# A change to a kernel

A Trainium2 kernel in raw Bass. Each change is traced through the code before it is run; then its result is given, and at the end why.

## The inputs

From the reference program:

~~~python
kernel_name = 'mk_macaron_d1_jaxref_r8_a0e4fb'
~~~

The reference program's inputs, by name, type and shape:

~~~text
L0_attn_x: float32 [8, 512, 128]
L0_attn_wq: float32 [128, 128]
L0_attn_bq: float32 [128]
L0_attn_wk: float32 [128, 128]
L0_attn_bk: float32 [128]
L0_attn_wv: float32 [128, 128]
L0_attn_bv: float32 [128]
L0_attn_wo: float32 [128, 128]
L0_attn_bo: float32 [128]
L0_ffn_W_r: float32 [128, 128]
L0_ffn_W_k: float32 [128, 128]
L0_ffn_W_v: float32 [128, 128]
L0_ffn_mu_r: float32 [128]
L0_ffn_mu_k: float32 [128]
~~~

## The kernel

This version passes the check below. Lines that stand in the diff are not repeated here, as marked.

~~~python
import numpy as np
import concourse.bass as bass
from concourse import mybir
from contextlib import ExitStack
W_R, W_K, W_V, WQ, WK, WV, WO = range(7)
MU_R, MU_K, BQ, BV = range(4)
BK, BO = range(2)
HEADS = 16
LN_EPS = 1e-5
DEN_EPS = 1e-6
def macaron_block(nc: bass.Bass, x: bass.AP, weights: bass.AP, columns: bass.AP, rows: bass.AP, out: bass.AP):
    fp32 = mybir.dt.float32
    bf16 = mybir.dt.bfloat16
    ALU = mybir.AluOpType
    ACT = mybir.ActivationFunctionType
    B, S, D = x.shape
    P = 128
    T = S // P
    DH = D // HEADS
    assert D == P and S == 512
    UNITS = 3 * B
    MV = nc.vector.BN_AGGR_DIM
    def ffn(u):
        return 0 <= u < B or 2 * B <= u < UNITS
    def att(u):
        return B <= u < 2 * B
    def layers(u):
# ... lines 28 to 33 stand in the diff
    with ctx:
        def sb(name, shape, dt=fp32):
            return ctx.enter_context(nc.sbuf_tensor(name, shape, dt))
        def sem(name):
            return ctx.enter_context(nc.semaphore(name))
        X = sb("X", [P, B, T, D])
        W = sb("W", [P, 7, D])
        Wv4 = sb("Wv4", [P, D])
        COL = sb("COL", [P, 4])
        ROW = sb("ROW", [P, 2, D])
        prev_mu = sb("prev_mu", [P, 2])
        bv_heads = sb("bv_heads", [P, D])
        bv_wo = sb("bv_wo", [P, D])
        ident = sb("ident", [P, P])
        head_mask = sb("head_mask", [P, HEADS, DH])
        head_of = sb("head_of", [P, HEADS])
# ... lines 50 to 56 stand in the diff
        stats = ring("stats", 4, [P, T, nc.vector.BN_STATS_DIM])
        mean_var = ring("mean_var", 4, [P, T, MV])
        var_eps = ring("var_eps", 4, [P, T])
        rstd = ring("rstd", 4, [P, T])
        neg_mean = ring("neg_mean", 4, [P, T])
        shift = ring("shift", 4, [P, T])
        xn = ring("xn", 4, [P, T, D])
        xnT = ring("xnT", 3, [P, S])
        xkT = ring("xkT", 2, [P, S])
        xrT = ring("xrT", 2, [P, S])
        kpos = ring("kpos", 2, [P, S])
        kact = ring("kact", 2, [P, S])
        gate = ring("gate", 2, [P, T, D])
        gated = ring("gated", 2, [P, T, D])
        ek = ring("ek", 2, [P, T, D])
        rk = ring("rk", 2, [P, T, D])
        kf = ring("kf", 2, [P, T, D])
        eq = ring("eq", 2, [P, S])
        rq = ring("rq", 2, [P, S])
        qfT = ring("qfT", 2, [P, S])
        gram = ring("gram", 2, [P, D])
        kf2 = ring("kf2", 2, [P, T // 2, D])
        kf1 = ring("kf1", 2, [P, D])
        ksum = ring("ksum", 2, [P, 1])
        ksum_head = ring("ksum_head", 2, [P, HEADS])
        kvT = ring("kvT", 2, [P, D])
        kvo = ring("kvo", 2, [P, D])
        den = ring("den", 2, [P, T, HEADS])
        z = ring("z", 2, [P, T, HEADS])
        z_wide = ring("z_wide", 2, [P, T, HEADS, DH])
        qzT = ring("qzT", 2, [P, S])
        bank = [ctx.enter_context(nc.psum_tensor(f"bank{i}", [P, 512], fp32)) for i in range(8)]
        bank_T = bank[0:2]
        bank_K, bank_R, bank_V = bank[2:4], bank[4:6], bank[6:8]
# ... lines 91 to 97 stand in the diff
        bias_ready = sem("bias_ready")
        bias_step = sem("bias_step")
        setup_done = sem("setup_done")
        stats_done = sem("stats_done")
        mean_var_ready = sem("mean_var_ready")
        var_eps_done = sem("var_eps_done")
        rstd_ready = sem("rstd_ready")
        xn_ready = sem("xn_ready")
        t_ready = sem("t_ready")
        xnT_ready = sem("xnT_ready")
        mu_x_ready = sem("mu_x_ready")
        shift_ready = sem("shift_ready")
        xn_act_ready = sem("xn_act_ready")
        bo_added = sem("bo_added")
        kf2_done = sem("kf2_done")
        kf1_ready = sem("kf1_ready")
        bv_wo_ps_ready = sem("bv_wo_ps_ready")
        bv_wo_ready = sem("bv_wo_ready")
        xk_ready = sem("xk_ready")
        xr_ready = sem("xr_ready")
        k_ready = sem("k_ready")
        r_ready = sem("r_ready")
        kpos_done = sem("kpos_done")
        kact_ready = sem("kact_ready")
        gate_ready = sem("gate_ready")
        v_ready = sem("v_ready")
        gated_ready = sem("gated_ready")
        x_gated = sem("x_gated")
        ak_ready = sem("ak_ready")
        aq_ready = sem("aq_ready")
        ek_ready = sem("ek_ready")
        eq_ready = sem("eq_ready")
        kf_ready = sem("kf_ready")
        qf_ready = sem("qf_ready")
        gram_ps_ready = sem("gram_ps_ready")
        ksum_ps_ready = sem("ksum_ps_ready")
        gram_ready = sem("gram_ready")
        ksum_ready = sem("ksum_ready")
        kvT_ps_ready = sem("kvT_ps_ready")
        kvT_ready = sem("kvT_ready")
        den_ps_ready = sem("den_ps_ready")
        den_done = sem("den_done")
        z_ready = sem("z_ready")
        z_wide_ready = sem("z_wide_ready")
        zT_ready = sem("zT_ready")
        kvo_ps_ready = sem("kvo_ps_ready")
        kvo_ready = sem("kvo_ready")
        qz_ready = sem("qz_ready")
# ... lines 146 to 153 stand in the diff
        @block.sync
        def _(sp):
# ... lines 156 to 162 stand in the diff
        def _(pool):
            nc.gpsimd.memset(ident[:], 0.0).then_inc(pool_step, 1)
            nc.gpsimd.memset(minus_half[:], -0.5).then_inc(pool_step, 1)
# ... lines 166 to 171 stand in the diff
                if u >= 4:
                    pool.wait_ge(xn_act_ready, u - 3)
                nc.gpsimd.tensor_scalar(var_eps[r][:], mean_var[r][:, :, 1], 1.0, LN_EPS, ALU.mult,
                                        ALU.add).then_inc(var_eps_done, 1)
                nc.gpsimd.tensor_scalar(neg_mean[r][:], mean_var[r][:, :, 0], -1.0, 0.0, ALU.mult, ALU.add)
                pool.wait_ge(var_eps_done, u + 1)
# ... lines 178 to 188 stand in the diff
                pool.wait_ge(kf_ready, n)
                if n > 2:
                    pool.wait_ge(ksum_ps_ready, n - 2)
                nc.gpsimd.tensor_tensor(kf2[u % 2][:], k[:, 0:T // 2, :], k[:, T // 2:T, :], ALU.add).then_inc(kf2_done, 1)
# ... lines 193 to 201 stand in the diff
                pool.wait_ge(pool_step, 4)
                for lo in range(2):
                    base, sign = ((0, 1), (DH - 1, -1))[lo]
                    nc.gpsimd.affine_select(out=head_mask[:], in_=head_mask[:], compare_op=ALU.is_ge, fill=0.0,
                                            base=base, pattern=[[-sign * DH, HEADS], [0, DH]],
                                            channel_multiplier=sign).then_inc(masks_made, 1)
                    nc.gpsimd.affine_select(out=head_of[:], in_=head_of[:], compare_op=ALU.is_ge, fill=0.0,
                                            base=base, pattern=[[-sign * DH, HEADS]],
# ... lines 210 to 242 stand in the diff
                    if atts(u) > 3:
                        act.wait_ge(aq_ready, atts(u) - 3)
                    nc.scalar.activation(xnT[u % 3][:], bank_T[u % 2][:], ACT.Copy).then_inc(xnT_ready, 1)
                else:
                    if layers(u) > 2:
                        act.wait_ge(k_ready, layers(u) - 2)
                        act.wait_ge(r_ready, layers(u) - 2)
# ... lines 250 to 267 stand in the diff
                if n > 2:
# ... lines 269 to 274 stand in the diff
                if n > 2:
                    act.wait_ge(kf_ready, n - 2)
# ... lines 277 to 282 stand in the diff
                if n > 2:
# ... lines 284 to 289 stand in the diff
                if n > 2:
                    act.wait_ge(zT_ready, n - 2)
# ... lines 292 to 323 stand in the diff
                    dve.wait_ge(x_loaded[c], 16)
                elif u < 2 * B:
                    dve.wait_ge(x_gated, c + 1)
                else:
                    dve.wait_ge(x_attended, c + 1)
                if u >= 4:
                    dve.wait_ge(shift_ready, u - 3)
# ... lines 331 to 340 stand in the diff
                if u >= 4:
                    dve.wait_ge(t_ready, u - 3)
                    if att(u - 4):
                        dve.wait_ge(gram_ps_ready, atts(u - 4))
                for t in range(T):
                    if t in act_tiles(u):
                        continue
# ... lines 348 to 353 stand in the diff
                prev = bank_T[u % 2][:, 0:S - 1]
                for mixed, m, ready in ((xkT, MU_K, xk_ready), (xrT, MU_R, xr_ready)):
# ... lines 356 to 361 stand in the diff
                dve.wait_ge(gate_ready, n)
                if n > 2:
                    dve.wait_ge(x_gated, n - 2)
# ... lines 365 to 370 stand in the diff
                if n > 2:
                    dve.wait_ge(gram_ps_ready, n - 2)
# ... lines 373 to 400 stand in the diff
                nc.vector.tensor_scalar(den[u % 2][:].rearrange("p t h -> p (t h)"), bank_d[:, 64:64 + T * HEADS],
# ... lines 402 to 472 stand in the diff
                if u >= 2:
                    if ffn(u - 2):
                        pe.wait_ge(xr_ready, layers(u - 2))
                    else:
                        pe.wait_ge(xnT_ready, atts(u - 2))
# ... lines 478 to 486 stand in the diff
                    pe.wait_ge(ek_ready, B)
# ... lines 488 to 493 stand in the diff
                if n > 2:
                    pe.wait_ge(gate_ready, n - 2)
                if u == 2 * B:
                    pe.wait_ge(eq_ready, B)
                if u == 2 * B + 1:
                    pe.wait_ge(qz_ready, B)
                for t in range(T):
# ... lines 501 to 506 stand in the diff
                if n > 2:
# ... lines 508 to 513 stand in the diff
                    pe.wait_ge(x_attended, B)
                for t in range(T):
# ... lines 516 to 521 stand in the diff
                if n == 1:
                    pe.wait_ge(bias_ready, 1)
# ... lines 524 to 534 stand in the diff
                    pe.wait_ge(gate_ready, B - 1)
# ... lines 536 to 541 stand in the diff
                if n == 1:
                    pe.wait_ge(kpos_done, B)
                if n > 1:
                    pe.wait_ge(kvo_ready, n - 1)
                for t in range(T):
# ... lines 547 to 552 stand in the diff
                if n == 1:
                    pe.wait_ge(gated_ready, B - 1)
# ... lines 555 to 564 stand in the diff
                pe.wait_ge(ksum_ready, n)
                for t in range(T):
# ... lines 567 to 572 stand in the diff
                if n == 1:
                    pe.wait_ge(gate_ready, B)
                if n > 1:
                    pe.wait_ge(qz_ready, n - 1)
                for t in range(T):
# ... lines 578 to 587 stand in the diff
                pe.wait_ge(qz_ready, n)
                if n == 1:
                    pe.wait_ge(gated_ready, B)
                if n > 1:
                    pe.wait_ge(x_attended, n - 1)
                for t in range(T):
# ... lines 594 to 627 stand in the diff
    given = {k: np.ascontiguousarray(v) for k, v in inputs.items()}
    arrays = {
        "x": given["L0_attn_x"],
        "weights": np.concatenate([given[f"L0_ffn_{n}"].T for n in ("W_r", "W_k", "W_v")]
                                  + [given[f"L0_attn_{n}"] for n in ("wq", "wk", "wv", "wo")], axis=0),
        "columns": np.stack([given["L0_ffn_mu_r"], given["L0_ffn_mu_k"], given["L0_attn_bq"], given["L0_attn_bv"]],
                            axis=1),
        "rows": np.stack([given["L0_attn_bk"], given["L0_attn_bo"]], axis=0),
    }
    arrays = {k: np.ascontiguousarray(v) for k, v in arrays.items()}
    nc = bacc.Bacc("TRN2", target_bir_lowering=False, num_devices=1)
    args = [nc.dram_tensor(k, v.shape, mybir.dt.from_np(v.dtype), kind="ExternalInput").ap() for k, v in arrays.items()]
    out = nc.dram_tensor("out", arrays["x"].shape, mybir.dt.float32, kind="ExternalOutput").ap()
    macaron_block(nc, *args, out)
    r = run(nc, [arrays], core_ids=[0])
    return r.results[0]["out"]
~~~

## The check

Each version is built for the chip and then run in the instruction-level simulator with its race detector on. The run must end, and the outputs must be finite and agree with the reference within bounds. A version can fail by a data race, a semaphore race, a deadlock, NaN or inf, wrong values, a read of memory that it has not written, or a refusal by the build. The simulator fills memory that was never written with NaN and refuses most reads of bytes that still belong to an earlier tile. The race detector takes semaphore waits and drains, with what follows from them, as order. Queue order serves between TensorE's matmuls and transposes, except in the row-tile case below; on another engine it does not order a compute instruction's write after an earlier compute instruction's read, whatever the distance. It also counts as data races, when nothing orders them, two engines on one PSUM bank and 32-partition quadrant, reads included; two matmuls from different row tiles of one tiling mode into one bank and quadrant; and two Pool instructions in which different Q7 cores both read or both write the same 16 partitions, the cores being counted from each operand's start partition. A wait on an engine's compute instruction covers its earlier compute instructions. Most reads of SBUF or PSUM bytes last written under another tensor's name are refused, padding included.

## Change 1, to the kernel above

~~~diff
--- before.py
+++ after.py
@@ -28,6 +28,10 @@
         return u + 1 if u < B else B if u < 2 * B else u + 1 - B
     def atts(u):
         return min(max(u + 1 - B, 0), B)
+    def of(kind):
+        return lambda stage: lambda u, *rest: stage(u, *rest) if kind(u) else None
+    def unit(u):
+        return 0 <= u < UNITS
     def act_tiles(u):
         return range(1, T) if att(u) else range(2, T)
     ctx = ExitStack()
@@ -50,7 +54,7 @@
         ones = sb("ones", [P, 1])
         minus_half = sb("minus_half", [P, T])
         third = sb("third", [P, P], bf16)
-        bias_k = sb("bias_k", [P, T, D], bf16)
+        bias_k = sb("bias_k", [P, D], bf16)
         part = [sb(f"part{n}", [P, D], bf16 if n < 2 else fp32) for n in range(4)]
         def ring(name, n, shape):
             return [sb(f"{name}{i}", shape) for i in range(n)]
@@ -91,7 +95,10 @@
         bank_k, bank_q, bank_d = bank[2], bank[4], bank[6]
         bank_g, bank_z, bank_o = bank[3], bank[5], bank[7]
         x_loaded = [sem(f"x_loaded{c}") for c in range(B)]
-        consts_loaded = sem("consts_loaded")
+        columns_loaded = sem("columns_loaded")
+        weights_loaded = sem("weights_loaded")
+        rows_loaded = sem("rows_loaded")
+        x_gated_last = sem("x_gated_last")
         id_made = sem("id_made")
         masks_made = sem("masks_made")
         pool_step = sem("pool_step")
@@ -146,8 +153,8 @@
         o_ready = sem("o_ready")
         x_attended = sem("x_attended")
         stored = sem("stored")
-        N_CONST = 3
-        STEPS = range(-4, UNITS + 1)
+        WARM = 50
+        BY_VECTOR = (UNITS - 1,)
         block = ctx.enter_context(nc.Block())
         def tiles(ap):
             return ap.rearrange("(t p) d -> p t d", p=P)
@@ -156,7 +163,10 @@
             for c in range(B):
                 sp.dma_start(X[:, c], tiles(x[c])).then_inc(x_loaded[c], 16)
             for c in range(B):
-                sp.wait_ge(x_gated, B + c + 1)
+                if 2 * B + c in BY_VECTOR:
+                    sp.wait_ge(x_gated_last, 1)
+                else:
+                    sp.wait_ge(x_gated, B + c + 1)
                 sp.dma_start(tiles(out[c]), X[:, c]).then_inc(stored, 16)
             sp.wait_ge(stored, 16 * B)
         @block.gpsimd
@@ -166,6 +176,7 @@
             pool.wait_ge(pool_step, 2)
             nc.gpsimd.affine_select(out=ident[:], in_=ident[:], compare_op=ALU.not_equal, fill=1.0, base=0,
                                     pattern=[[-1, P]], channel_multiplier=1).then_inc(id_made, 1)
+            @of(unit)
             def rstd_of(u):
                 r = u % 4
                 pool.wait_ge(mean_var_ready, u + 1)
@@ -178,11 +189,15 @@
                 nc.gpsimd.tensor_tensor(rstd[r][:], var_eps[r][:], minus_half[:], ALU.pow).then_inc(rstd_ready, 1)
                 pool.wait_ge(rstd_ready, u + 1)
                 nc.gpsimd.tensor_tensor(shift[r][:], neg_mean[r][:], rstd[r][:], ALU.mult).then_inc(shift_ready, 1)
+            @of(att)
             def add_bo(u):
+                if u == B:
+                    pool.wait_ge(rows_loaded, 16)
                 pool.wait_ge(xn_ready, u + 1)
                 pool.wait_ge(xn_act_ready, u + 1)
                 bo = ROW[:, BO, :].unsqueeze(1).to_broadcast([P, T, D])
                 nc.gpsimd.tensor_tensor(X[:, u % B], X[:, u % B], bo, ALU.add).then_inc(bo_added, 1)
+            @of(att)
             def sum_kf(u):
                 n = atts(u)
                 k = kf[u % 2]
@@ -193,9 +208,26 @@
                 pool.wait_ge(kf2_done, n)
                 nc.gpsimd.tensor_tensor(kf1[u % 2][:], kf2[u % 2][:, 0, :], kf2[u % 2][:, 1, :],
                                         ALU.add).then_inc(kf1_ready, 1)
+            @of(lambda u: ffn(u) and u not in BY_VECTOR)
             def add_gated(u):
                 pool.wait_ge(gated_ready, layers(u))
                 nc.gpsimd.tensor_tensor(X[:, u % B], X[:, u % B], gated[u % 2][:], ALU.add).then_inc(x_gated, 1)
+            def split_bk():
+                pool.wait_ge(rows_loaded, 16)
+                a, b, rest, rest2 = part
+                R = ROW[:, BK, :]
+                nc.gpsimd.tensor_copy(a[:], R).then_inc(bias_step, 1)
+                pool.wait_ge(bias_step, 1)
+                nc.gpsimd.tensor_tensor(rest[:], R, a[:], ALU.subtract).then_inc(bias_step, 1)
+                pool.wait_ge(bias_step, 2)
+                nc.gpsimd.tensor_copy(b[:], rest[:]).then_inc(bias_step, 1)
+                pool.wait_ge(bias_step, 3)
+                nc.gpsimd.tensor_tensor(rest2[:], rest[:], b[:], ALU.subtract).then_inc(bias_step, 1)
+                pool.wait_ge(bias_step, 4)
+                for q, p in enumerate((a, b, rest2)):
+                    rows32 = slice(32 * q, 32 * q + 32)
+                    nc.gpsimd.tensor_copy(bias_k[rows32], p[rows32])
+                nc.gpsimd.memset(bias_k[96:128], 0.0).then_inc(bias_ready, 1)
             def masks():
                 nc.gpsimd.memset(head_mask[:], 1.0).then_inc(pool_step, 1)
                 nc.gpsimd.memset(head_of[:], 1.0).then_inc(pool_step, 1)
@@ -210,33 +242,54 @@
                                             channel_multiplier=sign).then_inc(masks_made, 1)
                     pool.wait_ge(masks_made, 2 * lo + 2)
             masks()
-            for s in STEPS:
-                if att(s - 1):
-                    sum_kf(s - 1)
-                if ffn(s - 1):
-                    add_gated(s - 1)
-                if 0 <= s + 4 < UNITS:
-                    rstd_of(s + 4)
-                if s == 0:
-                    pool.wait_ge(consts_loaded, 16 * N_CONST)
-                if att(s + 2):
-                    add_bo(s + 2)
+            rstd_of(0)
+            rstd_of(1)
+            rstd_of(2)
+            rstd_of(3)
+            split_bk()
+            rstd_of(4)
+            rstd_of(5)
+            rstd_of(6)
+            for s in range(2, 8):
+                add_gated(s - 2)
+                rstd_of(s + 5)
+            for s in range(8, 16):
+                sum_kf(s - 1)
+                add_gated(s - 2)
+                rstd_of(s + 5)
+                add_bo(s - 1)
+            sum_kf(15)
+            rstd_of(21)
+            add_bo(15)
+            rstd_of(22)
+            for s in range(18, 22):
+                add_gated(s - 2)
+                rstd_of(s + 5)
+            add_gated(20)
+            add_gated(21)
+            add_gated(22)
         @block.scalar
         def _(act):
-            act.dma_start(COL[:], columns).then_inc(consts_loaded, 16)
-            act.dma_start(W[:], weights.rearrange("(i p) d -> p i d", p=P)).then_inc(consts_loaded, 16)
-            act.dma_start(ROW[:], rows.partition_broadcast(P)).then_inc(consts_loaded, 16)
-            def normalize(u):
-                r, c = u % 4, u % B
-                act.wait_ge(shift_ready, u + 1)
-                if u >= 4:
-                    act.wait_ge(t_ready, u - 3)
-                    if att(u - 4):
-                        act.wait_ge(gram_ps_ready, atts(u - 4))
-                for t in act_tiles(u):
-                    last = nc.scalar.activation(xn[r][:, t, :], X[:, c, t, :], ACT.Identity,
-                                                bias=shift[r][:, t:t + 1], scale=rstd[r][:, t:t + 1])
-                last.then_inc(xn_act_ready, 1)
+            act.dma_start(COL[:], columns).then_inc(columns_loaded, 16)
+            act.dma_start(W[:], weights.rearrange("(i p) d -> p i d", p=P)).then_inc(weights_loaded, 16)
+            act.dma_start(ROW[:], rows.partition_broadcast(P)).then_inc(rows_loaded, 16)
+            @of(unit)
+            def normalize(u, n):
+                r, c, mine = u % 4, u % B, act_tiles(u)
+                if n >= len(mine):
+                    return
+                if n == 0:
+                    act.wait_ge(shift_ready, u + 1)
+                    if u >= 4:
+                        act.wait_ge(t_ready, u - 3)
+                        if att(u - 4):
+                            act.wait_ge(gram_ps_ready, atts(u - 4))
+                t = mine[n]
+                done = nc.scalar.activation(xn[r][:, t, :], X[:, c, t, :], ACT.Identity,
+                                            bias=shift[r][:, t:t + 1], scale=rstd[r][:, t:t + 1])
+                if t == T - 1:
+                    done.then_inc(xn_act_ready, 1)
+            @of(unit)
             def take_xnT(u):
                 act.wait_ge(t_ready, u + 1)
                 if att(u):
@@ -250,18 +303,21 @@
                     nc.scalar.activation(xkT[u % 2][:], bank_T[u % 2][:], ACT.Copy, scale=COL[:, MU_K:MU_K + 1])
                     nc.scalar.activation(xrT[u % 2][:], bank_T[u % 2][:], ACT.Copy,
                                          scale=COL[:, MU_R:MU_R + 1]).then_inc(mu_x_ready, 1)
+            @of(ffn)
             def relu_k(u):
                 n = layers(u)
                 act.wait_ge(k_ready, n)
                 if n > 2:
                     act.wait_ge(kact_ready, n - 2)
                 nc.scalar.activation(kpos[u % 2][:], bank_K[u % 2][:], ACT.Relu).then_inc(kpos_done, 1)
+            @of(ffn)
             def square_k(u):
                 n = layers(u)
                 act.wait_ge(kpos_done, n)
                 if n > 2:
                     act.wait_ge(v_ready, n - 2)
                 nc.scalar.activation(kact[u % 2][:], kpos[u % 2][:], ACT.Square).then_inc(kact_ready, 1)
+            @of(ffn)
             def gate_of(u):
                 n = layers(u)
                 act.wait_ge(r_ready, n)
@@ -269,6 +325,7 @@
                     act.wait_ge(gated_ready, n - 2)
                 nc.scalar.activation(gate[u % 2][:].rearrange("p t d -> p (t d)"), bank_R[u % 2][:], ACT.Tanh,
                                      scale=0.5).then_inc(gate_ready, 1)
+            @of(att)
             def features_k(u):
                 n = atts(u)
                 act.wait_ge(ak_ready, n)
@@ -277,6 +334,7 @@
                 flat = [r[u % 2][:].rearrange("p t d -> p (t d)") for r in (ek, rk)]
                 nc.scalar.activation(flat[0], bank_k[:], ACT.Exp)
                 nc.scalar.activation(flat[1], bank_k[:], ACT.Relu).then_inc(ek_ready, 1)
+            @of(att)
             def features_q(u):
                 n = atts(u)
                 act.wait_ge(aq_ready, n)
@@ -284,6 +342,7 @@
                     act.wait_ge(qf_ready, n - 2)
                 nc.scalar.activation(eq[u % 2][:], bank_q[:], ACT.Exp, bias=COL[:, BQ:BQ + 1])
                 nc.scalar.activation(rq[u % 2][:], bank_q[:], ACT.Relu, bias=COL[:, BQ:BQ + 1]).then_inc(eq_ready, 1)
+            @of(att)
             def widen_z(u):
                 n = atts(u)
                 act.wait_ge(z_ready, n)
@@ -292,32 +351,80 @@
                 nc.scalar.activation(z_wide[u % 2][:].rearrange("p t h e -> p (t h) e"),
                                      z[u % 2][:].rearrange("p t h -> p (t h)").unsqueeze(2).to_broadcast([P, T * HEADS, DH]),
                                      ACT.Copy).then_inc(z_wide_ready, 1)
+            @of(att)
             def take_gram(u):
                 n = atts(u)
                 act.wait_ge(gram_ps_ready, n)
                 nc.scalar.activation(gram[u % 2][:], bank_g[:, 0:D], ACT.Copy).then_inc(gram_ready, 1)
-            for s in STEPS:
-                if s == -2:
-                    act.wait_ge(consts_loaded, 16 * N_CONST)
-                if ffn(s):
-                    relu_k(s)
-                    square_k(s)
-                    gate_of(s)
-                if att(s):
-                    features_k(s)
-                    features_q(s)
-                if 0 <= s + 2 < UNITS:
-                    take_xnT(s + 2)
-                if att(s):
-                    take_gram(s)
-                if att(s - 1):
-                    widen_z(s - 1)
-                if 0 <= s + 3 < UNITS:
-                    normalize(s + 3)
+            normalize(0, 0)
+            normalize(0, 1)
+            normalize(1, 0)
+            normalize(1, 1)
+            take_xnT(0)
+            normalize(2, 0)
+            normalize(2, 1)
+            take_xnT(1)
+            normalize(3, 0)
+            relu_k(0)
+            normalize(3, 1)
+            square_k(0)
+            gate_of(0)
+            take_xnT(2)
+            normalize(4, 0)
+            relu_k(1)
+            normalize(4, 1)
+            square_k(1)
+            gate_of(1)
+            take_xnT(3)
+            for s in range(2, 8):
+                normalize(s + 3, 0)
+                relu_k(s)
+                normalize(s + 3, 1)
+                normalize(s + 3, 2)
+                square_k(s)
+                gate_of(s)
+                take_xnT(s + 2)
+            for s in range(8, 16):
+                normalize(s + 3, 0)
+                normalize(s + 3, 1)
+                normalize(s + 3, 2)
+                features_k(s)
+                features_q(s)
+                widen_z(s - 1)
+                take_xnT(s + 2)
+                take_gram(s)
+            normalize(19, 0)
+            relu_k(16)
+            normalize(19, 1)
+            square_k(16)
+            gate_of(16)
+            widen_z(15)
+            take_xnT(18)
+            normalize(20, 0)
+            relu_k(17)
+            normalize(20, 1)
+            square_k(17)
+            gate_of(17)
+            take_xnT(19)
+            for s in range(18, 22):
+                normalize(s + 3, 0)
+                relu_k(s)
+                normalize(s + 3, 1)
+                normalize(s + 3, 2)
+                square_k(s)
+                gate_of(s)
+                take_xnT(s + 2)
+            relu_k(22)
+            square_k(22)
+            gate_of(22)
+            relu_k(23)
+            square_k(23)
+            gate_of(23)
         @block.vector
         def _(dve):
             nc.vector.memset(ones[:], 1.0)
             nc.vector.memset(third[:], 1.0 / 32).then_inc(setup_done, 1)
+            @of(unit)
             def stats_of(u):
                 r, c = u % 4, u % B
                 if u < B:
@@ -331,10 +438,14 @@
                 for t in range(T):
                     last = nc.vector.bn_stats(stats[r][:, t, :], X[:, c, t, :])
                 last.then_inc(stats_done, 1)
+            @of(unit)
+            def gather_stats(u):
+                r = u % 4
                 dve.wait_ge(stats_done, u + 1)
                 for t in range(T):
                     last = nc.vector.bn_aggr(mean_var[r][:, t, :], stats[r][:, t, :])
                 last.then_inc(mean_var_ready, 1)
+            @of(unit)
             def normalize(u):
                 r, c = u % 4, u % B
                 dve.wait_ge(rstd_ready, u + 1)
@@ -348,6 +459,7 @@
                     last = nc.vector.tensor_scalar(xn[r][:, t, :], X[:, c, t, :], mean_var[r][:, t, 0:1],
                                                    rstd[r][:, t:t + 1], ALU.subtract, ALU.mult)
                 last.then_inc(xn_ready, 1)
+            @of(ffn)
             def mix(u):
                 n = layers(u)
                 dve.wait_ge(mu_x_ready, n)
@@ -356,6 +468,7 @@
                     rest = mixed[u % 2][:, 1:S]
                     nc.vector.scalar_tensor_tensor(out=rest, in0=prev, scalar=prev_mu[:, m:m + 1], in1=rest,
                                                    op0=ALU.mult, op1=ALU.add).then_inc(ready, 1)
+            @of(ffn)
             def gate_values(u):
                 n = layers(u)
                 dve.wait_ge(v_ready, n)
@@ -365,6 +478,7 @@
                 nc.vector.scalar_tensor_tensor(out=gated[u % 2][:].rearrange("p t d -> p (t d)"),
                                                in0=gate[u % 2][:].rearrange("p t d -> p (t d)"), scalar=1.0,
                                                in1=bank_V[u % 2][:], op0=ALU.add, op1=ALU.mult).then_inc(gated_ready, 1)
+            @of(att)
             def features_k(u):
                 n = atts(u)
                 dve.wait_ge(ek_ready, n)
@@ -373,28 +487,33 @@
                     dve.wait_ge(kf2_done, n - 2)
                 nc.vector.scalar_tensor_tensor(out=kf[u % 2][:], in0=ek[u % 2][:], scalar=1.0, in1=rk[u % 2][:],
                                                op0=ALU.min, op1=ALU.add).then_inc(kf_ready, 1)
+            @of(att)
             def features_q(u):
                 n = atts(u)
                 dve.wait_ge(eq_ready, n)
                 nc.vector.scalar_tensor_tensor(out=qfT[u % 2][:], in0=eq[u % 2][:], scalar=1.0, in1=rq[u % 2][:],
                                                op0=ALU.min, op1=ALU.add).then_inc(qf_ready, 1)
+            @of(att)
             def spread_ksum(u):
                 n = atts(u)
                 dve.wait_ge(ksum_ps_ready, n)
                 nc.vector.tensor_copy(ksum[u % 2][:], bank_d[:, 0:1])
                 nc.vector.tensor_scalar(ksum_head[u % 2][:], head_of[:], bank_d[:, 0:1], None,
                                         ALU.mult).then_inc(ksum_ready, 1)
+            @of(att)
             def take_kvo(u):
                 n = atts(u)
                 dve.wait_ge(kvo_ps_ready, n)
                 dve.wait_ge(ksum_ready, n)
                 nc.vector.scalar_tensor_tensor(out=kvo[u % 2][:], in0=bv_wo[:], scalar=ksum[u % 2][:], in1=bank_g[:, 0:D],
                                                op0=ALU.mult, op1=ALU.add).then_inc(kvo_ready, 1)
+            @of(att)
             def mask_kv(u):
                 n = atts(u)
                 dve.wait_ge(kvT_ps_ready, n)
                 nc.vector.tensor_tensor(kvT[u % 2][:], bank_g[:, 0:D], head_mask[:].rearrange("p h e -> p (h e)"),
                                         ALU.mult).then_inc(kvT_ready, 1)
+            @of(att)
             def z_of(u):
                 n = atts(u)
                 dve.wait_ge(den_ps_ready, n)
@@ -402,71 +521,113 @@
                                         DEN_EPS, None, ALU.add).then_inc(den_done, 1)
                 dve.wait_ge(den_done, n)
                 nc.vector.reciprocal(z[u % 2][:], den[u % 2][:]).then_inc(z_ready, 1)
+            @of(att)
             def scale_q(u):
                 n = atts(u)
                 dve.wait_ge(zT_ready, n)
                 nc.vector.tensor_tensor(qzT[u % 2][:], qfT[u % 2][:], bank_z[:], ALU.mult).then_inc(qz_ready, 1)
+            @of(att)
             def add_attended(u):
                 n = atts(u)
                 dve.wait_ge(o_ready, n)
                 dve.wait_ge(bo_added, n)
                 xc = X[:, u % B].rearrange("p t d -> p (t d)")
                 nc.vector.tensor_tensor(xc, xc, bank_o[:], ALU.add).then_inc(x_attended, 1)
-            def split_bk():
-                a, b, rest, rest2 = part
-                R = ROW[:, BK, :]
-                nc.vector.tensor_copy(a[:], R).then_inc(bias_step, 1)
-                dve.wait_ge(bias_step, 1)
-                nc.vector.tensor_tensor(rest[:], R, a[:], ALU.subtract).then_inc(bias_step, 1)
-                dve.wait_ge(bias_step, 2)
-                nc.vector.tensor_copy(b[:], rest[:]).then_inc(bias_step, 1)
-                dve.wait_ge(bias_step, 3)
-                nc.vector.tensor_tensor(rest2[:], rest[:], b[:], ALU.subtract).then_inc(bias_step, 1)
-                dve.wait_ge(bias_step, 4)
-                for q, p in enumerate((a, b, rest2)):
-                    rows32 = slice(32 * q, 32 * q + 32)
-                    nc.vector.tensor_copy(bias_k[rows32], p[rows32].unsqueeze(1).to_broadcast([32, T, D]))
-                nc.vector.memset(bias_k[96:128], 0.0).then_inc(bias_ready, 1)
-            for s in STEPS:
-                if s == -2:
-                    dve.wait_ge(consts_loaded, 16 * N_CONST)
-                    nc.vector.tensor_scalar(prev_mu[:], COL[:, 0:2], -1.0, 1.0, ALU.mult, ALU.add)
-                    nc.vector.tensor_scalar(Wv4[:], W[:, W_V, :], 0.25, None, ALU.mult).then_inc(setup_done, 1)
-                    dve.wait_ge(masks_made, 4)
-                    nc.vector.tensor_scalar(bv_heads[:], head_mask[:].rearrange("p h e -> p (h e)"), COL[:, BV:BV + 1],
-                                            None, ALU.mult).then_inc(setup_done, 1)
-                if s == -1:
-                    dve.wait_ge(setup_done, 3)
-                if s == 0:
-                    split_bk()
-                if s == 1:
-                    dve.wait_ge(bv_wo_ps_ready, 1)
-                    nc.vector.tensor_copy(bv_wo[:], bank[7][:, 0:D]).then_inc(bv_wo_ready, 1)
-                if att(s - 1):
-                    mask_kv(s - 1)
-                if ffn(s + 1):
-                    mix(s + 1)
-                if att(s):
-                    features_k(s)
-                if att(s - 1):
-                    spread_ksum(s - 1)
-                    take_kvo(s - 1)
-                if 0 <= s + 4 < UNITS:
-                    stats_of(s + 4)
-                if att(s - 1):
-                    z_of(s - 1)
-                if att(s):
-                    features_q(s)
-                if att(s - 1):
-                    scale_q(s - 1)
-                if 0 <= s + 3 < UNITS:
-                    normalize(s + 3)
-                if ffn(s):
-                    gate_values(s)
-                if att(s - 1):
-                    add_attended(s - 1)
+            @of(lambda u: u in BY_VECTOR)
+            def add_gated(u):
+                dve.wait_ge(gated_ready, layers(u))
+                c = u % B
+                nc.vector.tensor_tensor(X[:, c], X[:, c], gated[u % 2][:], ALU.add).then_inc(x_gated_last, 1)
+            def constants_of_columns():
+                dve.wait_ge(columns_loaded, 16)
+                nc.vector.tensor_scalar(prev_mu[:], COL[:, 0:2], -1.0, 1.0, ALU.mult, ALU.add).then_inc(setup_done, 1)
+                dve.wait_ge(setup_done, 2)
+                dve.wait_ge(masks_made, 4)
+                nc.vector.tensor_scalar(bv_heads[:], head_mask[:].rearrange("p h e -> p (h e)"), COL[:, BV:BV + 1],
+                                        None, ALU.mult).then_inc(setup_done, 1)
+            def quarter_of_Wv():
+                dve.wait_ge(weights_loaded, 16)
+                nc.vector.tensor_scalar(Wv4[:], W[:, W_V, :], 0.25, None, ALU.mult).then_inc(setup_done, 1)
+            def take_bv_wo():
+                dve.wait_ge(bv_wo_ps_ready, 1)
+                nc.vector.tensor_copy(bv_wo[:], bank[7][:, 0:D]).then_inc(bv_wo_ready, 1)
+            stats_of(0)
+            gather_stats(0)
+            stats_of(1)
+            gather_stats(1)
+            normalize(0)
+            stats_of(2)
+            gather_stats(2)
+            normalize(1)
+            stats_of(3)
+            gather_stats(3)
+            normalize(2)
+            constants_of_columns()
+            mix(0)
+            stats_of(4)
+            gather_stats(4)
+            quarter_of_Wv()
+            mix(1)
+            stats_of(5)
+            normalize(3)
+            gather_stats(5)
+            take_bv_wo()
+            mix(2)
+            stats_of(6)
+            normalize(4)
+            gather_stats(6)
+            gate_values(0)
+            for s in range(2, 8):
+                mix(s + 1)
+                stats_of(s + 5)
+                normalize(s + 3)
+                gather_stats(s + 5)
+                gate_values(s - 1)
+            for s in range(8, 16):
+                scale_q(s - 2)
+                mask_kv(s - 1)
+                stats_of(s + 5)
+                normalize(s + 3)
+                gather_stats(s + 5)
+                spread_ksum(s - 1)
+                take_kvo(s - 1)
+                features_k(s)
+                z_of(s - 1)
+                features_q(s)
+                add_attended(s - 2)
+                mix(s + 1)
+                gate_values(s - 1)
+            scale_q(14)
+            mask_kv(15)
+            spread_ksum(15)
+            take_kvo(15)
+            z_of(15)
+            mix(17)
+            stats_of(21)
+            normalize(19)
+            gather_stats(21)
+            add_attended(14)
+            scale_q(15)
+            mix(18)
+            stats_of(22)
+            normalize(20)
+            gather_stats(22)
+            add_attended(15)
+            gate_values(16)
+            for s in range(18, 22):
+                mix(s + 1)
+                stats_of(s + 5)
+                normalize(s + 3)
+                gather_stats(s + 5)
+                gate_values(s - 1)
+            mix(23)
+            gate_values(21)
+            gate_values(22)
+            gate_values(23)
+            add_gated(23)
         @block.tensor
         def _(pe):
+            @of(unit)
             def transpose_x(u):
                 pe.wait_ge(xn_ready, u + 1)
                 pe.wait_ge(xn_act_ready, u + 1)
@@ -478,9 +639,12 @@
                 for t in range(T):
                     last = nc.tensor.transpose(bank_T[u % 2][:, t * P:(t + 1) * P], xn[u % 4][:, t, :], ident[:])
                 last.then_inc(t_ready, 1)
+            @of(ffn)
             def ffn_k(u):
                 n = layers(u)
                 pe.wait_ge(xk_ready, n)
+                if u == 0:
+                    pe.wait_ge(weights_loaded, 16)
                 if n > 2:
                     pe.wait_ge(kpos_done, n - 2)
                 if u == 2 * B:
@@ -488,6 +652,7 @@
                 if u == 2 * B + 1:
                     pe.wait_ge(kvo_ready, B)
                 nc.tensor.matmul(bank_K[u % 2][:], W[:, W_K, :], xkT[u % 2][:], start=True, stop=True).then_inc(k_ready, 1)
+            @of(ffn)
             def ffn_r(u):
                 n = layers(u)
                 pe.wait_ge(xr_ready, n)
@@ -501,6 +666,7 @@
                     last = nc.tensor.matmul(bank_R[u % 2][:, t * P:(t + 1) * P], xrT[u % 2][:, t * P:(t + 1) * P],
                                             W[:, W_R, :], start=True, stop=True)
                 last.then_inc(r_ready, 1)
+            @of(ffn)
             def ffn_v(u):
                 n = layers(u)
                 pe.wait_ge(kact_ready, n)
@@ -508,6 +674,8 @@
                     pe.wait_ge(gated_ready, n - 2)
                 if u == 2 * B:
                     pe.wait_ge(den_done, B)
+                if u == 0:
+                    pe.wait_ge(setup_done, 4)
                 if u == 1:
                     pe.wait_ge(bv_wo_ready, 1)
                 if u == 2 * B + 1:
@@ -516,6 +684,7 @@
                     last = nc.tensor.matmul(bank_V[u % 2][:, t * P:(t + 1) * P], kact[u % 2][:, t * P:(t + 1) * P],
                                             Wv4[:], start=True, stop=True)
                 last.then_inc(v_ready, 1)
+            @of(att)
             def att_k(u):
                 n = atts(u)
                 pe.wait_ge(xnT_ready, n)
@@ -524,11 +693,12 @@
                     pe.wait_ge(kpos_done, B - 1)
                 if n > 1:
                     pe.wait_ge(ek_ready, n - 1)
-                nc.tensor.matmul(bank_k[:], third[:], bias_k[:].rearrange("p t d -> p (t d)"), start=True, stop=False)
+                nc.tensor.matmul(bank_k[:], third[:], bias_k[:].unsqueeze(1).to_broadcast([P, T, D]), start=True, stop=False)
                 for t in range(T):
                     last = nc.tensor.matmul(bank_k[:, t * P:(t + 1) * P], xnT[u % 3][:, t * P:(t + 1) * P],
                                             W[:, WK, :], start=False, stop=(t == T - 1))
                 last.then_inc(ak_ready, 1)
+            @of(att)
             def att_q(u):
                 n = atts(u)
                 if n == 1:
@@ -536,6 +706,7 @@
                 if n > 1:
                     pe.wait_ge(eq_ready, n - 1)
                 nc.tensor.matmul(bank_q[:], W[:, WQ, :], xnT[u % 3][:], start=True, stop=True).then_inc(aq_ready, 1)
+            @of(att)
             def att_gram(u):
                 n = atts(u)
                 pe.wait_ge(kf_ready, n)
@@ -547,6 +718,7 @@
                     last = nc.tensor.matmul(bank_g[:, 0:D], xn[u % 4][:, t, :], kf[u % 2][:, t, :],
                                             start=(t == 0), stop=(t == T - 1))
                 last.then_inc(gram_ps_ready, 1)
+            @of(att)
             def att_ksum(u):
                 n = atts(u)
                 pe.wait_ge(kf1_ready, n)
@@ -555,10 +727,12 @@
                 if n > 1:
                     pe.wait_ge(den_done, n - 1)
                 nc.tensor.matmul(bank_d[:, 0:1], kf1[u % 2][:], ones[:], start=True, stop=True).then_inc(ksum_ps_ready, 1)
+            @of(att)
             def att_kv(u):
                 n = atts(u)
                 pe.wait_ge(gram_ready, n)
                 nc.tensor.matmul(bank_g[:, 0:D], W[:, WV, :], gram[u % 2][:], start=True, stop=True).then_inc(kvT_ps_ready, 1)
+            @of(att)
             def att_den(u):
                 n = atts(u)
                 pe.wait_ge(qf_ready, n)
@@ -567,6 +741,7 @@
                     last = nc.tensor.matmul(bank_d[:, 64 + t * HEADS:64 + (t + 1) * HEADS],
                                             qfT[u % 2][:, t * P:(t + 1) * P], ksum_head[u % 2][:], start=True, stop=True)
                 last.then_inc(den_ps_ready, 1)
+            @of(att)
             def att_z(u):
                 n = atts(u)
                 pe.wait_ge(z_wide_ready, n)
@@ -578,10 +753,12 @@
                     last = nc.tensor.transpose(bank_z[:, t * P:(t + 1) * P],
                                                z_wide[u % 2][:, t].rearrange("p h e -> p (h e)"), ident[:])
                 last.then_inc(zT_ready, 1)
+            @of(att)
             def att_kvo(u):
                 n = atts(u)
                 pe.wait_ge(kvT_ready, n)
                 nc.tensor.matmul(bank_g[:, 0:D], kvT[u % 2][:], W[:, WO, :], start=True, stop=True).then_inc(kvo_ps_ready, 1)
+            @of(att)
             def att_out(u):
                 n = atts(u)
                 pe.wait_ge(kvo_ready, n)
@@ -594,34 +771,71 @@
                     last = nc.tensor.matmul(bank_o[:, t * P:(t + 1) * P], qzT[u % 2][:, t * P:(t + 1) * P],
                                             kvo[u % 2][:], start=True, stop=True)
                 last.then_inc(o_ready, 1)
+            def keep_warm(n):
+                for _ in range(n):
+                    nc.tensor.matmul(bank[7][:, 0:P], third[:], third[:], start=True, stop=True)
+            def bv_by_wo():
+                pe.wait_ge(setup_done, 3)
+                pe.wait_ge(weights_loaded, 16)
+                nc.tensor.matmul(bank[7][:, 0:D], bv_heads[:], W[:, WO, :], start=True, stop=True).then_inc(bv_wo_ps_ready, 1)
+            pe.wait_ge(setup_done, 1)
+            keep_warm(WARM)
             pe.wait_ge(id_made, 1)
-            for s in STEPS:
-                if s == 0:
-                    pe.wait_ge(setup_done, 3)
-                    nc.tensor.matmul(bank[7][:, 0:D], bv_heads[:], W[:, WO, :], start=True, stop=True).then_inc(bv_wo_ps_ready, 1)
-                if att(s - 1):
-                    att_kv(s - 1)
-                if ffn(s):
-                    ffn_k(s)
-                    ffn_r(s)
-                if att(s):
-                    att_k(s)
-                if att(s - 1):
-                    att_ksum(s - 1)
-                    att_kvo(s - 1)
-                if att(s):
-                    att_q(s)
-                if att(s - 1):
-                    att_den(s - 1)
-                if 0 <= s + 2 < UNITS:
-                    transpose_x(s + 2)
-                if ffn(s):
-                    ffn_v(s)
-                if att(s):
-                    att_gram(s)
-                if att(s - 1):
-                    att_z(s - 1)
-                    att_out(s - 1)
+            transpose_x(0)
+            keep_warm(10)
+            transpose_x(1)
+            keep_warm(15)
+            ffn_k(0)
+            ffn_r(0)
+            bv_by_wo()
+            transpose_x(2)
+            ffn_k(1)
+            ffn_r(1)
+            transpose_x(3)
+            ffn_v(0)
+            for s in range(2, 8):
+                ffn_k(s)
+                ffn_r(s)
+                transpose_x(s + 2)
+                ffn_v(s - 1)
+            for s in range(8, 16):
+                att_kv(s - 1)
+                att_k(s)
+                att_ksum(s - 1)
+                att_kvo(s - 1)
+                att_q(s)
+                att_den(s - 1)
+                att_out(s - 2)
+                transpose_x(s + 2)
+                ffn_v(s - 1)
+                att_gram(s)
+                att_z(s - 1)
+            att_kv(15)
+            ffn_k(16)
+            ffn_r(16)
+            att_ksum(15)
+            att_kvo(15)
+            att_den(15)
+            att_out(14)
+            transpose_x(18)
+            att_z(15)
+            ffn_k(17)
+            ffn_r(17)
+            att_out(15)
+            transpose_x(19)
+            ffn_v(16)
+            for s in range(18, 22):
+                ffn_k(s)
+                ffn_r(s)
+                transpose_x(s + 2)
+                ffn_v(s - 1)
+            ffn_k(22)
+            ffn_r(22)
+            ffn_v(21)
+            ffn_k(23)
+            ffn_r(23)
+            ffn_v(22)
+            ffn_v(23)
 def kernel(**inputs):
     import concourse.bacc as bacc
     from concourse.bass_utils import run_bass_kernel_spmd as run
~~~

### Trace

1. The hunks in order; B=8, T=4, UNITS=24.
- Helpers `of(kind)` and `unit` are added; they make a stage do nothing outside its kind.
- `bias_k` shrinks from `[P, T, D]` to `[P, D]`.
- `consts_loaded` is split into `columns_loaded`, `weights_loaded` and `rows_loaded`; `x_gated_last` is new.
- `N_CONST` and `STEPS` go; `WARM` and `BY_VECTOR=(23,)` come; the SP store waits follow.
- Pool: `split_bk` moves here; `add_bo` waits for `rows_loaded`; the schedule is written out.
- ACT: three DMAs on three semaphores; `normalize(u, n)` does one tile; new schedule.
- DVE: `stats_of` is split into `stats_of` and `gather_stats`; `add_gated(23)`, `constants_of_columns`, `quarter_of_Wv` and `take_bv_wo` are added; new schedule.
- PE: waits on `weights_loaded` and `setup_done` 4; broadcast `bias_k`; `keep_warm` and `bv_by_wo` on bank 7; `att_out` one step later.

2. Do the unrolled lists cover each unit once? Pool `rstd_of`: 0–6, 7–12, 13–20, 21, 22, 23. Pool `add_gated`: 0–5, 6–7, 16–19, 20–22; DVE takes 23. ACT `normalize`: ffn units give n=0,1 (t=2,3), att units n=0,1,2 (t=1,2,3), and `t == T - 1` increments `xn_act_ready` once per unit. DVE `gate_values`: 0, 1–6, 7, 16, 17–20, 21–23. All are complete.

3. SP stores: c=0..6 wait `x_gated` 9..15; the Pool total is 8+7=15. c=7 waits `x_gated_last` 1. `add_gated(23)` on DVE waits `gated_ready` 16, which covers its earlier DVE reads of `X[:, 7]` and the write of `gated[1]`. The ACT reads come before through `xn_act_ready`, PE and `v_ready`. Closed.

4. Rings of statistics. `gather_stats(u)` overwrites `mean_var[u%4]`, last read on DVE by `normalize(u-4)`. At s=5, `gather_stats(10)` follows `normalize(6)`, issued at s=3, and `wait_ge(stats_done, 11)` covers it. Pool's overwrite of `rstd` waits `mean_var_ready`, which also stands after that normalize, and `xn_act_ready, u - 3` covers ACT's reads. Closed.

5. The constants. Removed waits: ACT, DVE and Pool each had `wait_ge(consts_loaded, 16 * N_CONST)`. Each engine's first reads, one at a time.
- Pool: `split_bk` begins with `pool.wait_ge(rows_loaded, 16)`; `add_bo(8)` waits too. Good.
- DVE: `constants_of_columns` waits `columns_loaded` 16 before `COL`; `quarter_of_Wv` waits `weights_loaded`. `mix(0)` reads `prev_mu` after `setup_done` 2. Good.
- PE: `ffn_k(0)` waits `weights_loaded` before `W`; `bv_by_wo` waits `setup_done` 3 and the weights. Good.
- ACT: the first reader is `take_xnT(0)`, with `scale=COL[:, MU_K:MU_K + 1]` and `scale=COL[:, MU_R:MU_R + 1]`. The new ACT list goes from `normalize(0, 0)` through `normalize(1, 1)` to `take_xnT(0)` with no wait on `columns_loaded` at all.

6. Does something else order the `COL` DMA before that read? `take_xnT(0)` takes `act.wait_ge(t_ready, u + 1)` and, in the else branch, waits only if `layers(u) > 2`, false at 0. The function is printed without a gap. `t_ready` 1 comes from `transpose_x(0)`. PE had waited `setup_done` 1 (the memset of `third`), `id_made` 1, `xn_ready` 1 and `xn_act_ready` 1. `xn_ready` 1 is DVE `normalize(0)`, issued after `stats_of(0)`, `stats_of(1)` and `rstd_ready` 1, ahead of `constants_of_columns`, the only place that waits `columns_loaded`. `xn_act_ready` 1 needs `shift_ready` 1, from Pool's `rstd_of(0)`, before `split_bk`. The loads under them are `x_loaded[0]` and `x_loaded[1]`, on SP. None carries `columns_loaded`.

7. Does issuing the DMA from ACT itself order it? The Trainium skill's DMA page says data has landed only once the full semaphore increment has arrived; issue on the same sequencer gives no completion. So the DMA write of `COL[:]` and ACT's read of columns 0 and 1 are unordered. `take_xnT(1)` has the same gap: `t_ready` 2 needs `normalize(1)` on DVE, still before `constants_of_columns`. Later units are covered through DVE's wait and `xk_ready`.

8. Might the read find NaN instead? `COL` is 2 KiB and its DMA is the first on ACT; the read waits for a 256 KiB tile of `x`, statistics, rstd and transposes. The values will very likely have landed, so the missing order shows rather than bad data.

9. `bias_k`: Pool writes rows 0–95 by three copies and 96–127 by memset with `bias_ready`; `att_k(8)` waits it, which covers the earlier copies. The moving operand `unsqueeze(1).to_broadcast([P, T, D])` is 512 columns with step 0 in a later dim, dim 0 still the partitions. The subtract steps wait `bias_step` 1..4. Closed.

10. Bank 7: `keep_warm` and `bv_by_wo` are both TensorE, in order; DVE's copy waits `bv_wo_ps_ready` and `ffn_v(1)` waits `bv_wo_ready`. Closed.

11. `att_out(u)` a step later. `take_kvo(10)` overwrites `kvo[0]` after `kvo_ps_ready` 3; PE issues `att_kvo(10)` at s=11, after `att_out(8)` at s=10. `scale_q(10)` overwrites `qzT[0]` after `zT_ready` 3, from PE at s=11, again later than `att_out(8)`. `features_q(10)` overwrites `qfT[0]`, read by `scale_q(8)` in the same step; `z_of(9)` between them waits its own `den_done`, covering that read. Bank 5 for `ffn_r(17)` waits `qz_ready` 8, and `att_z(15)` is issued before it; bank 3 waits `kvo_ready` 8. Closed.

12. Deadlock? `stats_of(8)` at s=3 needs `x_gated` 1, from `gate_values(0)` before the loop. `stats_of(16)` at s=11 needs `x_attended` 1, given at s=10; `stats_of(21)` needs 6, given at s=15. PE's `att_out(8)` at s=10 needs `scale_q(8)`, first in DVE's s=10; its `zT_ready` 1 comes from PE at s=9. No cycle is found.

13. Weighing: steps 5–7 give one fault, present on every schedule because no chain of waits joins the two accesses. The forecast is a data race on `COL` between ACT's own column DMA and `take_xnT(0)`. The other steps closed.

Verdict before the run: it fails with a data race (chance of passing: 4 in 100).

### Result

The version failed with a data race.

~~~text
RaceCondition: Single-core race (core 0)
READ(COL) without proper synchronization with prior op WRITE(COL) that updates columns_loaded to 16, but this READ only waited on columns_loaded >= 0. The prior op is SDMA packets on HWDGE queue of Activation (qActDynamicHW) engines 0,1,2,3,4,5,6,7,8,9,10,11,12,13,14,15 (#0 on engine 0).
Prior Instruction I-390 : ACT DMACopy out=[dt.float32@COL_set:[[4, 128], [1, 4]]] in=[dt.float32@columns_set:[[4, 128], [1, 4]]] queue=qActDynamicHW mode=Copy oob_is_err=True cce_op=AluOpType.bypass single_packet=False ant_dge_precooked=True  update:S[columns_loaded]+=16
Current Instruction I-400 : ACT Activation wait:S[t_ready]>=1 out=[dt.float32@xkT0_set:[[512, 128], [1, 512]]] in=[dt.float32@bank0_set:[[512, 128], [1, 512]], 0, dt.float32@COL_set+1:[[4, 128], [1, 1]], 0] func=ActivationFunctionType.Copy 
~~~

## Trying a fix

Steps 5 to 7 found this: I-390 writes `COL` and brings `columns_loaded` to 16, while I-400, the `xkT0` activation of `take_xnT(0)`, waits only for `t_ready` 1. ACT must wait there. Pool's partition-sliced copies in `split_bk` also lack a completion wait before `rstd_of(4)`.

~~~diff
--- before.py
+++ after.py
@@ -229,4 +229,5 @@
                     nc.gpsimd.tensor_copy(bias_k[rows32], p[rows32])
                 nc.gpsimd.memset(bias_k[96:128], 0.0).then_inc(bias_ready, 1)
+                pool.wait_ge(bias_ready, 1)
             def masks():
                 nc.gpsimd.memset(head_mask[:], 1.0).then_inc(pool_step, 1)
@@ -361,4 +362,5 @@
             normalize(1, 0)
             normalize(1, 1)
+            act.wait_ge(columns_loaded, 16)
             take_xnT(0)
             normalize(2, 0)
~~~

The full count of 16 orders the `COL` DMA before every later ACT read. The Pool wait keeps cores 0 and 1, which serve rows 32 to 127 in the sliced writes, apart from the other cores that serve those rows in `rstd_of(4)`. Both awaited increments depend on nothing issued after the wait, so no deadlock is expected. A second hidden race in the long rewritten schedule is the remaining risk, judged small. Chance of passing: 87 in 100.

The patched version passed the check.

The run confirms that the patched version passes in the simulator; it was not run on a chip. The full-count wait cures the missing order on `COL`. The Pool wait was not tested alone, so its need is not proven; it gives up the overlap of the last `bias_k` writes with `rstd_of(4)`. The ACT wait could also stand inside `take_xnT` under `u == 0`.

## Why change 1 failed

The deciding rule comes from the Trainium skill's DMA page: data has landed only at the full semaphore increment. Before the change, `if s == -2:` `act.wait_ge(consts_loaded, 16 * N_CONST)` stood ahead of `take_xnT(0)` on ACT.

By that page a chip has no order here either. A late DMA would give stale scales, though the long chain before the read makes that unlikely (not run).

The trace in hindsight. The forecast of the data race on `COL` was right.

Step 12 is false in "`x_gated` 1, from `gate_values(0)`": that function increments `gated_ready`, and Pool's `add_gated(0)` increments `x_gated`. Its conclusion stands.

Step 9's "Closed." skipped the Q7 cores. The copy into `bias_k[32:64]` starts its core count at 32, and in the failing version no wait orders it before `rstd_of(4)`, whose operands start at 0. The patched version adds that wait. Whether the check pairs different tensors was not run.

The pass supports the other closings only in the simulator, and it leaves that doubt open.

To carry over. When one shared load semaphore is split and a schedule is written out by hand, list for each engine its first read of every loaded tensor. Before that read, find a wait for the full count on that tensor's own semaphore, or a chain of waits that leads back to such a wait on another engine. This holds even on the engine that issued the DMA.
